# A change to a kernel

A Trainium2 kernel in raw Bass. Each change is traced through the code before it is run; then its result is given, and at the end why.

## The inputs

The reference program's inputs, by name, type and shape:

~~~text
L0_attn_x: float32 [4, 512, 512]
L0_attn_Wq: float32 [512, 16, 32]
L0_attn_bq: float32 [16, 32]
L0_attn_Wk: float32 [512, 16, 1]
L0_attn_bk: float32 [16, 1]
L0_attn_Wv: float32 [512, 16, 1]
L0_attn_bv: float32 [16, 1]
L0_ffn_weight: float32 [512, 512]
L0_ffn_bias: float32 [512]
L0_ffn_centroids: float32 [64, 512]
L0_ffn_assignments: int32 [512]
L0_c: float32 [4, 512]
L0_wmod: float32 [512, 3072]
L1_attn_w_q: float32 [512, 4096]
L1_attn_w_k: float32 [512, 1024]
L1_attn_w_v: float32 [512, 1024]
L1_attn_w_o: float32 [4096, 512]
L1_ffn_gate_wq: int32 [1792, 512]
L1_ffn_gate_scale: float32 [1792]
L1_ffn_up_wq: int32 [1792, 512]
L1_ffn_up_scale: float32 [1792]
L1_ffn_down_wq: int32 [512, 1792]
L1_ffn_down_scale: float32 [512]
L1_c: float32 [4, 512]
L1_wmod: float32 [512, 3072]
~~~

## The kernel

This version passes the check below. Parts that the changes do not touch are left out, as marked.

~~~python
from contextlib import ExitStack
import concourse.bass as bass
from concourse import mybir
ALU = mybir.AluOpType
ACT = mybir.ActivationFunctionType
AX = mybir.AxisListType
F32 = mybir.dt.float32
F32R = mybir.dt.float32r
BF16 = mybir.dt.bfloat16
I32 = mybir.dt.int32
P = 128
EPS = 1e-5
# ... lines 13 to 17 left out
def adaln_two_blocks(nc, x, Wq, bq, Wk, bk, Wv, bv, ffn_w, ffn_b, cent, assign, c0, wmod0,
                     w_q, w_k, w_v, w_o, gate_wq, gate_s, up_wq, up_s, down_wq, down_s, c1, wmod1, out):
    B, S, D = x.shape
    DC = D // P
    TB = S // P
    NT = B * TB
# ... lines 24 to 26 left out
    HD = P
    NQ = w_q.shape[1] // HD
    NKV = w_k.shape[1] // HD
    GQ = NQ // NKV
    F = gate_wq.shape[0]
    FC = F // P
    QSCALE = float(HD) ** -0.5
    PAIR = 2
    assert D == 512 and S == 512 and E0 * H0 == D and GQ * HD == D and F % P == 0
    x_t = x.rearrange("b (t p) d -> b p t d", p=P)
    out_t = out.rearrange("b (t p) d -> b p t d", p=P)
    mid = nc.dram_tensor("x_mid", [B, S, D], F32, kind="Internal").ap()
    mid_t = mid.rearrange("b (t p) d -> b p t d", p=P)
    att = nc.dram_tensor("attended", [B, S, D], F32, kind="Internal").ap()
    att_t = att.rearrange("b (t p) d -> b p t d", p=P)
    ctx = ExitStack()
    with ctx:
        names = [0]
        def sb(stack, name, shape, dt):
            names[0] += 1
            return stack.enter_context(nc.sbuf_tensor(f"{name}_{names[0]}", shape, dt))
        def sem(name):
            names[0] += 1
            return ctx.enter_context(nc.semaphore(f"{name}_{names[0]}"))
        ps = ctx.enter_context(nc.psum_tensor("ps", [P, 8, 512], F32))
        ident = sb(ctx, "ident", [P, P], F32)
        ident_b = sb(ctx, "ident_b", [P, P], BF16)
        mod = [sb(ctx, f"mod{layer}", [P, NM, B], F32) for layer in range(2)]
        mv_2 = sb(ctx, "mv_2", [P, NT, 2], F32)
        rstd_2 = sb(ctx, "rstd_2", [P, NT], F32)
        def gate_rows(pe, bank, layer, which, b):
            for c in range(DC):
                col = mod[layer][:, DC * which + c, b:b + 1].to_broadcast([P, P])
                last = nc.tensor.transpose(ps[:, bank, c * P:(c + 1) * P], col, ident[:])
            return last
        def mod_rows(bank, layer, wm, cT, column):
            for k in range(DC):
                last = nc.tensor.matmul(ps[0:B, bank, :], cT[:, layer, k, :], wm[:, k, column:column + D],
                                        start=(k == 0), stop=(k == DC - 1))
            return last
        def mods_finish(link, layer, turned_mods, first, end, tmp):
            m = mod[layer]
# ... lines 69 to 79 left out
        def tile_stats(link, xt, stats, mv):
            for t in range(TB):
                last = nc.vector.bn_stats(stats[:, t, :], xt[:, t, :])
# ... lines 83 to 87 left out
        def normalise(link, xt, mv, std, xh):
            link(nc.vector.reciprocal(std[:], std[:]))
            for t in range(TB):
                last = nc.vector.tensor_scalar(xh[:, t, :], xt[:, t, :], mv[:, t, 0:1], std[:, t:t + 1],
                                               ALU.subtract, ALU.mult)
            return last
        def turn_chunk(bank, xh, c):
            for t in range(TB):
                last = nc.tensor.transpose(ps[:, bank, t * P:(t + 1) * P], xh[:, t, c * P:(c + 1) * P], ident[:])
            return last
        def modulate(dst, bank, layer, scale, shift, c, b):
# ... lines 99 to 111 stand in the diff
            sp.dma_start(wk_in[:], wk_v[:, :, bass.ts(g, HD)]).then_inc(kv_in, 16)
            sp.dma_start(wv_in[:], wv_v[:, :, bass.ts(g, HD)]).then_inc(kv_in, 16)
        l0 = ExitStack()
        with l0:
            X = sb(l0, "X", [P, NT, D], F32)
            w_in = sb(l0, "w_in", [P, DC, D], F32)
            cen_in = sb(l0, "cen_in", [NCL, D], F32)
            bias_r = sb(l0, "bias_r", [P, D], F32)
            asg = sb(l0, "asg", [NCL, D], I32)
            ld_ffn = sem("ld_ffn")
            a = ExitStack()
            with a:
                wm0 = sb(a, "wm0", [P, DC, 6 * D], F32)
                wm1_b = sb(a, "wm1_b", [P, DC, 2 * D], F32)
# ... lines 126 to 132 stand in the diff
                bcat = sb(a, "bcat", [P, 3 * E0], F32)
                stats = sb(a, "stats", [P, TB, 6], F32)
                mv = sb(a, "mv", [P, TB, 2], F32)
                std = sb(a, "std", [P, TB], F32)
                xh = sb(a, "xh", [P, TB, D], F32)
                hT = sb(a, "hT", [P, DC, S], F32)
# ... lines 139 to 143 left out
                ld_c, ld_w, ld_b = (sem(n) for n in ("ld_c", "ld_w", "ld_b"))
                ld_wm = [sem(f"ld_wm{k}") for k in range(6)]
                ld_x = [sem(f"ld_x{b}") for b in range(B)]
                consts, silu_done, ct_turned, ct_copied = (sem(n) for n in ("consts", "silu", "ct_turned", "ct_copied"))
                rows_full, rows_copied, mods_ps, mods_done, chain = (sem(n) for n in (
                    "rows_full", "rows_copied", "mods_ps", "mods_done", "chain"))
                mrow = sb(a, "mrow", [B, 2, D], F32)
                var_done, std_done, xh_done, turned, hT_done = (sem(n) for n in ("var", "std", "xh", "turned", "hT"))
                projected, logits, ex_done, upd_done, wcat_done = (sem(n) for n in ("projected", "logits", "ex", "upd", "wcat"))
                gates_ps, x1_done = sem("gates_ps"), sem("x1")
                BANK_R, BANK_T, BANK_P, BANK_G = 0, 2, 6, 7
                turned_mods = [ps[:, BANK_P, TB * 3 * E0 + k * NM * B:TB * 3 * E0 + (k + 1) * NM * B] for k in range(2)]
                at_c = TB * 3 * E0 + 2 * NM * B
                turned_c = ps[:, BANK_P, at_c:at_c + 2 * DC * B]
                MODS = [(layer, v) for layer in range(2) for v in range(6)]
                MODS_BEHIND = {0: range(3, 5), 1: range(5, 7), 2: range(7, 10), 3: range(10, 12)}
                with nc.Block() as block:
                    @block.sync
                    def _(sp):
                        for layer, c in enumerate((c0, c1)):
                            sp.dma_start(c_in[:, layer, :], c).then_inc(ld_c, 16)
                        sp.dma_start(X[:, 0:TB, :], x_t[0]).then_inc(ld_x[0], 16)
# ... lines 166 to 175 left out
                        for b in range(1, B):
                            if b < 3:
                                load_wm(wm0[:, :, 2 * D * b:2 * D * (b + 1)], wmod0, b, ld_wm[b])
                            sp.dma_start(X[:, b * TB:(b + 1) * TB, :], x_t[b]).then_inc(ld_x[b], 16)
# ... lines 180 to 194 left out
                        pool.wait_ge(consts, 2)
                        nc.gpsimd.tensor_copy(ident_b[:], ident[:]).then_inc(consts, 1)
                        for b in range(B):
                            Xb = X[:, b * TB:(b + 1) * TB, :]
                            pool.wait_ge(upd_done, b + 1)
                            nc.gpsimd.tensor_tensor(Xb, Xb, upd[:], ALU.add).then_inc(x1_done, 1)
# ... lines 201 to 207 stand in the diff
                            act.wait_ge(var_done, b + 1)
                            nc.scalar.activation(std[:], mv[:, :, 1], ACT.Sqrt).then_inc(std_done, 1)
                        def transposed(b):
                            if b == 0:
                                act.wait_ge(mods_done, 1)
                            else:
# ... lines 214 to 217 left out
                        def copy_rows(m):
# ... lines 219 to 221 left out
                            nc.scalar.activation(mrow[:, m % 2, :], ps[0:B, BANK_R + m % 2, :], ACT.Copy).then_inc(rows_copied, 1)
# ... lines 223 to 236 left out
                    def _(dve):
# ... lines 238 to 242 left out
                        def statistics(b):
                            dve.wait_ge(ld_x[b], 16)
# ... lines 245 to 247 left out
                        def normal(b):
# ... lines 249 to 251 left out
                            normalise(link, X[:, b * TB:(b + 1) * TB, :], mv, std, xh).then_inc(xh_done, 1)
# ... lines 253 to 302 left out
                        mods_finish(link, 0, turned_mods[0], MOD_SB, 6, tmp_g)
                        mods_finish(link, 1, turned_mods[1], 0, 6, tmp_g)
                    @block.tensor
                    def _(pe):
                        pe.wait_ge(consts, 2)
                        pe.wait_ge(silu_done, 1)
# ... lines 309 to 315 stand in the diff
                            pe.wait_ge(xh_done, b + 1)
                            for c in range(DC):
                                if b >= 1:
                                    pe.wait_ge(hT_done, DC * (b - 1) + c + 1)
                                turn_chunk(BANK_T + c, xh, c).then_inc(turned, 1)
                        def make_rows(m):
                            layer, which = MODS[m]
# ... lines 323 to 325 left out
                            wm, first = (wm0, 0) if layer == 0 else (wm1_a, 0) if which < 4 else (wm1_b, 4)
                            mod_rows(BANK_R + m % 2, layer, wm, cT, D * (which - first)).then_inc(rows_full, 1)
                        def turn_rows(m):
                            layer, which = MODS[m]
                            pe.wait_ge(rows_copied, m + 1)
                            for c in range(DC):
                                k = (which * DC + c) * B
                                last = nc.tensor.transpose(turned_mods[layer][:, k:k + B], mrow[:, m % 2, c * P:(c + 1) * P],
# ... lines 334 to 364 left out
            f = ExitStack()
            with f:
# ... lines 367 to 372 left out
                xh = sb(f, "xh", [P, TB, D], F32)
                hT = sb(f, "hT", [P, DC, S], F32)
                hP = [sb(f, f"hP{i}", [P, 2, DC, S], F32R) for i in range(2)]
# ... lines 376 to 386 left out
                clid = sb(f, "clid", [NCL, 1], I32)
# ... lines 388 to 395 left out
                names_ = ("chain", "var", "std", "xh", "turned", "hT", "hi", "lo", "cen_ps", "cenT", "w_ps", "wf", "w_hi",
                          "w_lo", "lgps", "lg", "ex", "iota", "zeroed", "bias_hi", "bias", "top_done", "top_ps", "selb", "rsel_ps",
                          "rsel", "gate_ps", "gsel", "dense", "drained", "u_done", "x2", "stored",
                          "var_2", "std_2", "rstd_2", "xh_2", "turned_2", "hf_2", "hi_2", "lo_2")
                s = {n: sem("f_" + n) for n in names_}
                BANK_L, BANK_X = 0, 1
                BANK_T, BANK_D = 2, 6
                hf2 = [hT[:], xh[:]]
                with nc.Block() as block:
                    @block.sync
                    def _(sp):
                        for t in range(NT):
                            sp.wait_ge(s["x2"], t + 1)
                            sp.dma_start(mid_t[t // TB][:, t % TB, :], X[:, t, :]).then_inc(s["stored"], 16)
                        sp.wait_ge(s["stored"], 16 * NT)
# ... lines 411 to 426 left out
                    def _(act):
                        def root(b):
                            act.wait_ge(s["var"], b + 1)
                            nc.scalar.activation(std[:], mv[:, :, 1], ACT.Sqrt).then_inc(s["std"], 1)
                        def transposed(b):
                            if b >= 1:
                                act.wait_ge(s["lgps"], b)
                                act.wait_ge(s["lo"], DC * b)
# ... lines 435 to 440 left out
                        def drain(t):
# ... lines 442 to 444 left out
                            nc.scalar.activation(dense[:, t, :], ps[:, BANK_D + t % 2, :], ACT.Copy).then_inc(s["drained"], 1)
                        act.wait_ge(s["cen_ps"], 1)
                        nc.scalar.activation(cenT[:], ps[:, BANK_X, 0:DC * NCL].rearrange("p (c k) -> p c k", c=DC),
                                             ACT.Copy).then_inc(s["cenT"], 1)
                        for c in range(DC):
                            act.wait_ge(s["w_ps"], c + 1)
                            nc.scalar.activation(wf[:, c, :], ps[:, BANK_T + c, :], ACT.Copy).then_inc(s["wf"], 1)
                            nc.scalar.activation(wT[0][:, c, :], ps[:, BANK_T + c, :], ACT.Copy).then_inc(s["w_hi"], 1)
                            if c == 1:
                                root(0)
                        nc.scalar.activation(bias_hi[:], bias_r[0:ROW_LO + 1, :], ACT.Copy).then_inc(s["bias_hi"], 1)
                        act.wait_ge(s["zeroed"], 1)
                        nc.scalar.activation(bias_p[0:1, :], bias_r[0:1, :], ACT.Copy).then_inc(s["bias"], 1)
# ... lines 458 to 468 left out
                        nc.scalar.activation(rsel[:], ps[:, BANK_L, :], ACT.Copy).then_inc(s["rsel"], 1)
                        for i in range(PAIR):
                            tiles = slice(TB * i, TB * (i + 1))
                            act.wait_ge(s["var_2"], i + 1)
                            nc.scalar.activation(rstd_2[:, tiles], mv_2[:, tiles, 1], ACT.Sqrt).then_inc(s["std_2"], 1)
                            act.wait_ge(s["rstd_2"], i + 1)
                            for t in range(TB * i, TB * (i + 1)):
                                last = nc.scalar.activation(xh[:, t % TB, :], X[:, t, :], ACT.Identity, bias=shift[:, t:t + 1],
                                                            scale=rstd_2[:, t:t + 1])
                            last.then_inc(s["xh_2"], 1)
                            for c in range(DC):
# ... lines 480 to 483 left out
                                modulate(hA[0][:, c, i * S:(i + 1) * S], BANK_T + c, 1, MOD_CA, MOD_SA, c, i).then_inc(s["hi_2"], 1)
                        tiles = slice(TB * PAIR, NT)
                        act.wait_ge(s["var_2"], PAIR + 1)
                        nc.scalar.activation(rstd_2[:, tiles], mv_2[:, tiles, 1], ACT.Sqrt).then_inc(s["std_2"], 1)
                    @block.vector
                    def _(dve):
# ... lines 490 to 496 left out
                        def normal(b):
# ... lines 498 to 500 left out
                            normalise(link, X[:, b * TB:(b + 1) * TB, :], mv, std, xh).then_inc(s["xh"], 1)
# ... lines 502 to 511 left out
                        for b in range(B):
                            for c in range(DC):
                                dve.wait_ge(s["hi"], DC * b + c + 1)
                                nc.vector.tensor_tensor(hP[1][:, b % 2, c, :], hT[:, c, :], hP[0][:, b % 2, c, :].bitcast(F32),
                                                        ALU.subtract).then_inc(s["lo"], 1)
                            if b + 1 < B:
                                dve.wait_ge(s["xh"], b + 1)
# ... lines 519 to 560 left out
                        def inverse_2(i):
                            tiles = slice(TB * i, TB * (i + 1))
                            dve.wait_ge(s["std_2"], i + 1)
                            link(nc.vector.reciprocal(rstd_2[:, tiles], rstd_2[:, tiles]))
                            nc.vector.scalar_tensor_tensor(shift[:, tiles], mv_2[:, tiles, 0], -1.0, rstd_2[:, tiles],
                                                           ALU.mult, ALU.mult).then_inc(s["rstd_2"], 1)
                        def lows_2(i):
                            for c in range(DC):
                                dve.wait_ge(s["hi_2"], DC * i + c + 1)
                                nc.vector.tensor_tensor(hA[1][:, c, i * S:(i + 1) * S], hT[:, c, :],
                                                        hA[0][:, c, i * S:(i + 1) * S].bitcast(F32), ALU.subtract) \
# ... lines 572 to 589 left out
                        link(nc.vector.reciprocal(rstd_2[:, TB * PAIR:], rstd_2[:, TB * PAIR:]))
                    @block.tensor
                    def _(pe):
# ... lines 593 to 601 left out
                        def turn(b):
                            pe.wait_ge(s["xh"], b + 1)
                            for c in range(DC):
# ... lines 605 to 608 left out
                                turn_chunk(BANK_T + c, xh, c).then_inc(s["turned"], 1)
                        def linear(t):
# ... lines 611 to 616 left out
                            if r == 0:
                                pe.wait_ge(s["lo"], DC * (b + 1))
# ... lines 619 to 654 left out
                        for i in range(PAIR):
                            pe.wait_ge(s["xh_2"], i + 1)
                            for c in range(DC):
                                if i >= 1:
                                    pe.wait_ge(s["hi_2"], c + 1)
                                turn_chunk(BANK_T + c, xh, c).then_inc(s["turned_2"], 1)
        a = ExitStack()
        with a:
            NP = PAIR * TB
# ... lines 664 to 672 left out
            JOBS = ["V0", "K0", "Q0", "K1", "Q1", "V1"] + [f"Q{u}" for u in range(2, UNITS)] + \
                   [f"W{t}" for t in range(NP)]
            NJ = len(JOBS)
# ... lines 676 to 687 left out
            acc = sb(a, "acc", [P, NP, D], F32)
            wq_v = w_q.rearrange("(c p) n -> p c n", p=P)
            wo_v = w_o.rearrange("(g h p) n -> g p h n", p=P, h=GQ)
            wo_ld = sem("wo_ld")
            qkv_split, wo_split = sem("qkv_split"), sem("wo_split")
# ... lines 693 to 695 left out
            waits_seen = sem("waits_seen")
# ... lines 697 to 710 left out
            at = ExitStack()
            with at:
                with ExitStack() as early:
                    rows_1 = sb(early, "rows_1", [P, TB, D], F32)
                    hf = sb(early, "hf", [P, PAIR, DC, S], F32)
                kT = [sb(at, f"kT{i}", [P, PAIR, S], F32R) for i in range(2)]
                oT = [sb(at, f"oT{i}", [P, PAIR, GQ, S], F32R) for i in range(2)]
                vT = sb(at, "vT", [P, S], F32)
                V = [sb(at, f"V{i}", [P, PAIR, TB - 1, HD], F32R) for i in range(2)]
                qT = [sb(at, f"qT{i}", [P, 2, S - P], F32R) for i in range(2)]
# ... lines 721 to 729 left out
                job_full = sem("job_full")
                job_hi, kq_ready, v_copied = (sem(n) for n in ("job_hi", "kq_ready", "v_copied"))
                s_full, max_done, exp_done, rinv_done, p_ready = (sem(n) for n in (
                    "s_full", "max_done", "exp_done", "rinv_done", "p_ready"))
                t_full, t_hi, t_ready = (sem(n) for n in ("t_full", "t_hi", "t_ready"))
                o_full, o_hi, o_ready = (sem(n) for n in ("o_full", "o_hi", "o_ready"))
                w_hi, acc_done, cleared = (sem(n) for n in ("w_hi", "acc_done", "cleared"))
                gate_r = sb(at, "gate_r", [P, B, D], F32)
                mask = sb(at, "mask", [P, TB * P], F32)
                masked = sem("masked")
                gates_full, gates_copied, gated = (sem(n) for n in ("gates_full", "gates_copied", "gated"))
                n_xh, n_turned, n_hf, n_hi, n_lo = (sem("n_" + n) for n in ("xh", "turned", "hf", "hi", "lo"))
                ld_x = [sem(f"ld_x{i}") for i in range(PAIR)]
                stored = [sem(f"stored{t}") for t in range(NP)]
# ... lines 744 to 752 left out
                def full(g, name):
                    return NJ * g + (JOB[name] + 2)
# ... lines 755 to 758 left out
                def left(g, j):
                    name = JOBS[j]
                    if j < 0:
                        return acc_done, NP * g + (NP + j + 1)
                    if name[0] == "W":
                        return acc_done, NP * g + (NP + int(name[1:]) + 1)
# ... lines 765 to 767 left out
                with nc.Block() as block:
                    @block.sync
                    def _(sp):
                        for pair in range(B // PAIR):
                            if pair == 0:
                                load_q(sp, 0)
                            with sp.Fori(NKV * pair, NKV * (pair + 1)) as g:
                                sp.wait_ge(wo_split, GQ * g + GQ)
                                sp.dma_start(wo_in[:], wo_v[bass.ds(g % NKV, 1)].rearrange("g p h n -> p (g h) n")).then_inc(wo_ld, 16)
                                sp.wait_ge(qkv_split, NSPL * g + NSPL)
                                load_kv(sp, (g + 1) % NKV)
                                load_q(sp, (g + 1) % NKV)
                            for t in range(NP):
                                sp.wait_ge(gated, NP * pair + t + 1)
                                sp.dma_start(att_t[PAIR * pair + t // TB][:, t % TB, :], acc[:, t, :]).then_inc(stored[t], 16)
                        for t in range(NP):
                            sp.wait_ge(stored[t], 16 * (B // PAIR))
                    @block.gpsimd
                    def _(pool):
# ... lines 787 to 796 left out
                        for t in range(NP):
                            nc.gpsimd.memset(acc[:, t, :], 0.0).then_inc(cleared, 1)
                        pool.wait_ge(cleared, NP)
                        pool.sem_inc(wo_split, GQ)
                        for pair in range(B // PAIR):
                            with pool.Fori(NKV * pair, NKV * (pair + 1)) as g:
                                pool.wait_ge(wo_ld, 16 * g + 16)
                                pool.wait_ge(job_full, NJ * g + 1)
# ... lines 805 to 812 left out
                                split_qkv(pool, w_hi, HIS * g + HIS, lambda n: pool.wait_ge(job_full, full(g, last_use[n])))
                            for t in range(NP):
                                pool.wait_ge(acc_done, NP * NKV * (pair + 1) + t + 1)
# ... lines 816 to 818 left out
                            if pair + 1 < B // PAIR:
                                for t in range(NP):
                                    pool.wait_ge(stored[t], 16 * (pair + 1))
                                    nc.gpsimd.memset(acc[:, t, :], 0.0).then_inc(cleared, 1)
                    @block.tensor
                    def _(pe):
                        pe.sem_inc(job_full, 1)
                        for b in range(B):
                            gate_rows(pe, BANK_G[b], 1, MOD_GA, b).then_inc(gates_full, 1)
                        for pair in range(B // PAIR):
                            heads = NKV * pair
                            if pair >= 1:
# ... lines 831 to 833 left out
                                for i in range(PAIR):
                                    pe.wait_ge(n_xh, PAIR * (pair - 1) + i + 1)
                                    if i == 1:
                                        pe.wait_ge(acc_done, NP * heads + NP)
# ... lines 838 to 844 left out
                            with pe.Fori(NKV * pair, NKV * (pair + 1)) as g:
# ... lines 846 to 849 left out
                                def project(name, w, cols, b):
                                    bank = job_bank(name)
                                    for c in range(DC):
                                        for n, (i, k) in enumerate(((0, 0), (0, 1), (1, 0))):
                                            last = nc.tensor.matmul(ps[:, bank, :], w[i][:, c, cols],
                                                                    hT[k][:, c, b * S:(b + 1) * S],
                                                                    start=(c == 0 and n == 0), stop=(c == DC - 1 and n == 2))
                                    last.then_inc(job_full, 1)
# ... lines 858 to 909 left out
                                def out_project(t):
# ... lines 911 to 920 left out
                                    last.then_inc(job_full, 1)
# ... lines 922 to 955 left out
                                for t in range(TB, NP):
                                    out_project(t)
                    @block.scalar
                    def _(act):
                        def load_rows(pair):
                            nc.scalar.dma_start(probs_flat, mid_t[PAIR * pair]).then_inc(ld_x[0], 16)
                            nc.scalar.dma_start(rows_1[:], mid_t[PAIR * pair + 1]).then_inc(ld_x[1], 16)
                        act.sem_inc(exp_done, TB)
                        for b in range(B):
                            act.wait_ge(gates_full, b + 1)
                            nc.scalar.activation(gate_r[:, b, :], ps[:, BANK_G[b], :], ACT.Copy).then_inc(gates_copied, 1)
                        for pair in range(B // PAIR):
                            if pair >= 1:
                                act.wait_ge(t_full, NTJ * NKV * pair)
# ... lines 970 to 974 left out
                            with act.Fori(NKV * pair, NKV * (pair + 1)) as g:
                                def hi(name, dst, first, scale=1.0):
                                    j = JOB[name]
                                    act.wait_ge(job_full, full(g, JOBS[j]))
                                    bank = ps[:, BANK_J + j % 2, :]
                                    nc.scalar.activation(first, bank[:, 0:P], ACT.Copy, scale=scale)
                                    nc.scalar.activation(dst, bank[:, S - dst.shape[-1]:], ACT.Copy, scale=scale).then_inc(job_hi, 1)
                                def v_copy(b):
                                    j = JOB[f"V{b}"]
                                    act.wait_ge(job_full, full(g, JOBS[j]))
                                    nc.scalar.activation(vT[:], ps[:, BANK_J + j % 2, :], ACT.Copy).then_inc(v_copied, 1)
# ... lines 986 to 992 left out
                                def turned_hi(name, dst, col, single=None, single_col=0):
                                    act.wait_ge(t_full, turned(g, name))
                                    bank = ps[:, BANK_T + TJOB[name] % 2, :]
                                    if single is not None:
                                        nc.scalar.activation(single, bank[:, single_col:single_col + P], ACT.Copy)
                                    nc.scalar.activation(dst, bank[:, col:col + dst.shape[-1]], ACT.Copy).then_inc(t_hi, 1)
# ... lines 999 to 1016 left out
                                for u in range(UNITS):
                                    if u + 1 < UNITS:
                                        exps(u + 1)
                                    t_part(u, 0)
                                    t_part(u, 1)
                                    if u in STEP_Q:
                                        hi_q(STEP_Q[u])
                                    t_part(u, 2)
                                    act.wait_ge(o_full, UNITS * g + (u + 1))
# ... lines 1026 to 1031 stand in the diff
                        dve.sem_inc(o_ready, 1)
                        dve.sem_inc(acc_done, NP)
                        dve.wait_ge(masked, 2)
                        for pair in range(B // PAIR):
                            for i in range(PAIR if pair >= 1 else 0):
                                dve.wait_ge(ld_x[i], 16 * pair)
                                for t in range(TB):
                                    n = (PAIR * pair + i) * TB + t
                                    last = nc.vector.tensor_scalar(rows(i, t), rows(i, t), mv_2[:, n, 0:1], rstd_2[:, n:n + 1],
                                                                   ALU.subtract, ALU.mult)
                                last.then_inc(n_xh, 1)
                            for i in range(PAIR if pair >= 1 else 0):
                                for c in range(DC + 1):
                                    n = DC * (PAIR * (pair - 1) + i) + c
                                    if c < DC:
                                        dve.wait_ge(n_hf, n + 1)
                                        nc.vector.tensor_copy(hT[0][:, c, i * S:(i + 1) * S], hf[:, i, c, :]).then_inc(n_hi, 1)
                                    if c >= 1:
                                        dve.wait_ge(n_hi, n)
                                        nc.vector.tensor_tensor(hT[1][:, c - 1, i * S:(i + 1) * S], hf[:, i, c - 1, :],
                                                                hT[0][:, c - 1, i * S:(i + 1) * S].bitcast(F32),
                                                                ALU.subtract).then_inc(n_lo, 1)
                            with dve.Fori(NKV * pair, NKV * (pair + 1)) as g:
                                def lo(name, dst, hi_part, done, scale=1.0):
                                    j = JOB[name]
                                    dve.wait_ge(job_hi, NKQ * g + (KQ_JOBS.index(name) + 1))
                                    nc.vector.scalar_tensor_tensor(dst, ps[:, BANK_J + j % 2, S - dst.shape[-1]:], scale, hi_part.bitcast(F32),
                                                                   ALU.mult, ALU.subtract).then_inc(done, 1)
                                def lo_kq(name, dst, hi_part, scale=1.0):
                                    lo(name, dst, hi_part, kq_ready, scale)
# ... lines 1062 to 1089 left out
                                def add_out(t):
                                    j = JOB[f"W{t}"]
                                    dve.wait_ge(job_full, full(g, JOBS[j]))
# ... lines 1093 to 1116 left out
                                    nc.vector.tensor_tensor(oT[1][:, u // GQ, u % GQ, :], ps[:, BANK_V, :],
                                                            oT[0][:, u // GQ, u % GQ, :].bitcast(F32), ALU.subtract) \
                                        .then_inc(o_ready, 1)
                                    if u == 0:
                                        v_part(1)
                                for t in range(TB, NP):
                                    add_out(t)
# ... lines 1124 to 1194 stand in the diff
                    with sp.Fori(1, B) as n:
                        nxt = (n + 1) % B
                        sp.wait_ge(s["st"], 16 * TB * n)
                        sp.dma_start(xt[:, bass.ds((n + 1) % 2, 1)].rearrange("p k t d -> p (k t) d"),
                                     mid_t[bass.ds(nxt, 1)].rearrange("b p t d -> p (b t) d")).then_inc(s["ld_x"], 16)
                        for t in range(TB):
                            sp.wait_ge(s["x3"], TB * n + (TB + t - 1))
                            sp.dma_start(at[:, t % 2, :], att_t[bass.ds(nxt, 1), :, t, :].rearrange("b p d -> p (b d)")) \
                                .then_inc(ld_at[t % 2], 16)
                        for t in range(TB):
                            sp.wait_ge(s["y"], TB * n + (t + 1))
                            sp.dma_start(out_t[bass.ds(n, 1), :, t, :].rearrange("b p d -> p (b d)"),
                                         xt[:, bass.ds(n % 2, 1), t, :].rearrange("p k d -> p (k d)")).then_inc(s["st"], 16)
                    sp.wait_ge(s["st"], 16 * TB * B)
                @block.gpsimd
                def _(pool):
                    def add_attention(n, slot):
                        for t in range(TB):
                            pool.wait_ge(s["ld_x"], 16 * n + 32)
                            pool.wait_ge(ld_at[t % 2], 32 * n + 16 * (t // 2 + 1))
                            pool.sem_inc(waits_seen, 1)
                            x_ = xt[:, slot, t, :].rearrange("p k d -> p (k d)")
                            nc.gpsimd.tensor_tensor(x_, x_, at[:, t % 2, :], ALU.add).then_inc(s["x3"], 1)
                    add_attention(0, slice(1, 2))
                    with pool.Fori(1, B) as n:
                        add_attention(n, bass.ds((n + 1) % 2, 1))
# ... lines 1221 to 1230 stand in the diff
                    def modulated(r, b):
                        for c in range(DC):
                            act.wait_ge(s["turned"], DC * r + (c + 1))
                            act.wait_ge(s["lo"], DC * r + (c + 1))
                            bias = mod[1][:, DC * MOD_SB + c, bass.ds(b, 1)]
                            scale = mod[1][:, DC * MOD_CB + c, bass.ds(b, 1)]
# ... lines 1237 to 1239 left out
                    def batch(n, first):
                        for j in range(FC):
                            act.wait_ge(s["gate"], FC * n + (j + 1))
                            act.wait_ge(s["hid"], FC * n + (j + 1))
                            nc.scalar.activation(sg[:, j % 2, :], ps[:, 2 * (j % 2), :], ACT.Silu,
                                                 scale=gsc[:, j:j + 1]).then_inc(s["sg"], 1)
                            if first and j + AHEAD < FC:
                                for q in range(3 * (j + AHEAD), 3 * (j + AHEAD) + 3):
                                    cast(q)
                            act.wait_ge(s["hid"], FC * n + (j + 3))
                            nc.scalar.activation(hd[0][:, j, :], hid[:, j % 2, :], ACT.Copy).then_inc(s["hhi"], 1)
                            if j == J_ROOT:
# ... lines 1252 to 1263 stand in the diff
                @block.vector
                def _(dve):
                    def statistics(r, tile, t):
                        dve.wait_ge(s["x3"], TB * r + (t + 1))
                        nc.vector.bn_stats(stats[:, t, :], tile).then_inc(s["stat"], 1)
                    def variances(r):
# ... lines 1270 to 1276 left out
                    def normal(r, tiles, dst):
# ... lines 1278 to 1280 left out
                        for t in range(TB):
                            nc.vector.tensor_scalar(dst[:, t, :], tiles(t), mv[:, t, 0:1], std[:, t:t + 1],
                                                    ALU.subtract, ALU.mult).then_inc(s["xh"], 1)
                    def lows(r):
                        for c in range(DC):
                            dve.wait_ge(s["hi"], DC * r + (DC + c + 1))
                            nc.vector.tensor_tensor(hT[1][:, c, :], hf[:, c % 2, :], hT[0][:, c, :].bitcast(F32),
                                                    ALU.subtract).then_inc(s["lo"], 1)
                    def prepare(q):
                        j = q // 3
                        dve.wait_ge(s["w_turned"], q + 1)
                        bank = ps[:, BANK_W + q % 3, 0:D // 2].bitcast(BF16)
                        if q % 3 < 2:
                            nc.vector.tensor_copy((gw, uw)[q % 3][:, :, j * P:(j + 1) * P],
                                                  bank.rearrange("p (c o) -> p c o", c=DC)).then_inc(s["prepped"], 1)
                        else:
                            nc.vector.tensor_copy(dw[:, j, :], bank).then_inc(s["prepped"], 1)
                    def batch(n, first, here, other):
                        for j in range(FC):
                            q = FC * n + j
                            dve.wait_ge(s["up"], q + 1)
                            dve.wait_ge(s["sg"], q + 1)
                            dve.wait_ge(s["hlo"], q + 1)
                            nc.vector.scalar_tensor_tensor(hid[:, j % 2, :], ps[:, 2 * (j % 2) + 1, :], usc[:, j:j + 1],
                                                           sg[:, j % 2, :], ALU.mult, ALU.mult).then_inc(s["hid"], 1)
                            if first and j + AHEAD < FC:
                                for w in range(3 * (j + AHEAD), 3 * (j + AHEAD) + 3):
                                    prepare(w)
                            dve.wait_ge(s["hhi"], q + 1)
                            nc.vector.tensor_tensor(hd[1][:, j, :], hid[:, j % 2, :], hd[0][:, j, :].bitcast(F32),
                                                    ALU.subtract).then_inc(s["hlo"], 1)
# ... lines 1312 to 1315 left out
                        normal(n + 1, other, xh)
                        for t in range(TB):
                            q = TB * n + t
                            dve.wait_ge(s["down"], q + 1)
                            gate = dgb[:, bass.ds(n, 1), :].rearrange("p b d -> p (b d)")
                            nc.vector.tensor_tensor(yt[:, t % 2, :], gate, ps[:, t, :], ALU.mult).then_inc(s["yt"], 1)
                            dve.wait_ge(s["yt"], q + 1)
                            nc.vector.tensor_tensor(here(t), here(t), yt[:, t % 2, :], ALU.add).then_inc(s["y"], 1)
                            if t == 0:
                                lows(n + 1)
                    dve.sem_inc(s["hid"], 2)
                    dve.sem_inc(s["lo"], 2)
                    dve.sem_inc(s["hlo"], 1)
                    dve.wait_ge(s["ld_x"], 16)
                    dve.wait_ge(ld_at_first, 16)
                    for t in range(TB + 1):
                        if t < TB:
                            nc.vector.tensor_tensor(xt[:, 0, t, :], xt[:, 0, t, :], at_first[:, t, :], ALU.add).then_inc(s["x3"], 1)
                        if t >= 1:
                            statistics(0, xt[:, 0, t - 1, :], t - 1)
# ... lines 1336 to 1338 left out
                    normal(0, lambda t: xt[:, 0, t, :], xt[:, 1])
# ... lines 1340 to 1342 left out
                    dve.wait_ge(s["ld_dsc"], 16)
                    for b in range(B):
                        dve.wait_ge(s["gates"], b + 1)
                        nc.vector.tensor_tensor(dgb[:, b, :], dsc[:], ps[:, b, :], ALU.mult).then_inc(s["dgb"], 1)
                    dve.wait_ge(ld_s, 32)
                    batch(0, True, lambda t: xt[:, 0, t, :], lambda t: xt[:, 1, t, :])
                    with dve.Fori(1, B) as n:
                        def tile(k):
                            return lambda t: xt[:, bass.ds((n + k) % 2, 1), t, :].rearrange("p k d -> p (k d)")
                        batch(n, False, tile(0), tile(1))
                @block.tensor
                def _(pe):
                    def turn(r, src):
                        pe.wait_ge(s["xh"], TB * r + TB)
# ... lines 1357 to 1359 left out
                    def turn_weights(q):
                        pe.wait_ge(s["cast"], q + 1)
                        if q >= 3:
                            pe.wait_ge(s["prepped"], q - 2)
                        bank = ps[:, BANK_W + q % 3, 0:D // 2].bitcast(BF16)
                        for c in range(DC):
                            last = nc.tensor.transpose(bank[:, c * P:(c + 1) * P], wb[:, q % WB, c * P:(c + 1) * P], ident_b[:])
                        last.then_inc(s["w_turned"], 1)
                    def down(n, t):
                        pe.wait_ge(s["hlo"], FC * n + FC)
                        for j in range(FC):
                            if j == FC - 1:
                                pe.wait_ge(s["hlo"], FC * n + (FC + 1))
                            for h in range(2):
                                last = nc.tensor.matmul(ps[:, t, :], hd[h][:, j, t * P:(t + 1) * P], dw[:, j, :],
                                                        start=(j == 0 and h == 0), stop=(j == FC - 1 and h == 1))
                        last.then_inc(s["down"], 1)
                    def batch(n, first):
                        for j in range(FC):
                            if j == 0:
                                pe.wait_ge(s["lo"], DC * n + (DC + 2))
                            if first:
                                pe.wait_ge(s["prepped"], 3 * j + 3)
                                if j < 2:
                                    pe.wait_ge(s["dgb"], 2 * j + 2)
                            elif j < 2:
                                pe.wait_ge(s["y"], TB * n + (2 * j + 2 - TB))
                            pe.wait_ge(s["hid"], FC * n + (j + 1))
                            for w, bank, done in ((gw, 2 * (j % 2), "gate"), (uw, 2 * (j % 2) + 1, "up")):
# ... lines 1389 to 1393 left out
                            if first and j + AHEAD < FC:
                                for q in range(3 * (j + AHEAD), 3 * (j + AHEAD) + 3):
                                    turn_weights(q)
                        down(n, 0)
                        if first:
                            pe.wait_ge(s["prepped"], NW)
                        turn(n + 1, xh)
                        for t in range(1, TB):
                            down(n, t)
                    for b in range(B):
                        gate_rows(pe, b, 1, MOD_GB, b).then_inc(s["gates"], 1)
                    for q in range(3):
                        turn_weights(q)
                    pe.wait_ge(s["prepped"], 3)
                    turn(0, xt[:, 1])
# ... lines 1409 to 1434 left out
~~~

## The check

Each version is built for the chip and then run in the instruction-level simulator with its race detector on. The run must end, and the outputs must be finite and agree with the reference within bounds. A version can fail by a data race, a semaphore race, a deadlock, NaN or inf, wrong values, a read of memory that it has not written, or a refusal by the build. The simulator fills memory that was never written with NaN and refuses most reads of bytes that still belong to an earlier tile. The race detector takes semaphore waits and drains, with what follows from them, as order. Queue order serves between TensorE's matmuls and transposes, except in the row-tile case below; on another engine it does not order a compute instruction's write after an earlier compute instruction's read, whatever the distance. It also counts as data races, when nothing orders them, two engines on one PSUM bank and 32-partition quadrant, reads included; two matmuls from different row tiles of one tiling mode into one bank and quadrant; and two Pool instructions in which different Q7 cores both read or both write the same 16 partitions, the cores being counted from each operand's start partition. A wait on an engine's compute instruction covers its earlier compute instructions. Most reads of SBUF or PSUM bytes last written under another tensor's name are refused, padding included.

## Change 1, to the kernel above

~~~diff
--- before.py
+++ after.py
@@ -99,13 +99,34 @@
             return nc.scalar.activation(dst, ps[:, bank, :], ACT.Identity,
                                         bias=mod[layer][:, DC * shift + c, b:b + 1],
                                         scale=mod[layer][:, DC * scale + c, b:b + 1])
+        WB = 4
+        wb = sb(ctx, "wb", [P, WB, D], BF16)
         with ExitStack() as early:
             wm1_a = sb(early, "wm1_a", [P, DC, 4 * D], F32)
+        with ExitStack() as late:
+            xt = sb(late, "xt", [P, 2, TB, D], F32)
+            xh_m = sb(late, "xh_m", [P, TB, D], F32)
+            at_first = sb(late, "at_first", [P, TB, D], F32)
+        raw = xh_m[:].bitcast(I32)
         second = ctx.enter_context(ExitStack())
         hA = [sb(second, f"hA{i}", [P, DC, PAIR * S], F32R) for i in range(2)]
         wk_in = sb(second, "wk_in", [P, DC, HD], F32)
         wv_in = sb(second, "wv_in", [P, DC, HD], F32)
         kv_in, q_in = sem("kv_in"), sem("q_in")
+        ld_raw = [sem(f"ld_raw{k}") for k in range(WB)]
+        ld_xm, ld_at_first, cast_done = sem("ld_xm"), sem("ld_at_first"), sem("cast_done")
+        g_v = gate_wq.rearrange("(j p) i -> j p i", p=P)
+        u_v = up_wq.rearrange("(j p) i -> j p i", p=P)
+        d_v = down_wq.rearrange("(o p) (j i) -> j p o i", p=P, i=P)
+        def load_weights(dma, q):
+            j, slot = q // 3, q % WB
+            if q % 3 < 2:
+                dma(raw[:, slot, :], (g_v, u_v)[q % 3][j]).then_inc(ld_raw[slot], 16)
+            else:
+                dma(raw[:, slot, :].rearrange("p (o i) -> p o i", i=P), d_v[j]).then_inc(ld_raw[slot], 16)
+        def cast_weights(act, q):
+            act.wait_ge(ld_raw[q % WB], 16 * (q // WB + 1))
+            nc.scalar.activation(wb[:, q % WB, :], raw[:, q % WB, :], ACT.Copy).then_inc(cast_done, 1)
         wk_v = w_k.rearrange("(c p) n -> p c n", p=P)
         wv_v = w_v.rearrange("(c p) n -> p c n", p=P)
         def load_kv(sp, g):
@@ -126,7 +147,6 @@
                 cT = sb(a, "cT", [P, 2, DC, B], F32)
                 tmp_g = sb(a, "tmp_g", [P, 2, DC, B], F32)
                 c_in = sb(a, "c_in", [B, 2, D], F32)
-                c_act = sb(a, "c_act", [B, 2, D], F32)
                 wq_in = sb(a, "wq_in", [P, DC, D], F32)
                 wcat = sb(a, "wcat", [P, DC, 3 * E0], F32)
                 bq_in = sb(a, "bq_in", [P, D], F32)
@@ -201,7 +221,7 @@
                     @block.scalar
                     def _(act):
                         act.wait_ge(ld_c, 32)
-                        nc.scalar.activation(c_act[:], c_in[:], ACT.Silu).then_inc(silu_done, 1)
+                        nc.scalar.activation(c_in[:], c_in[:], ACT.Silu).then_inc(silu_done, 1)
                         act.wait_ge(ct_turned, 1)
                         nc.scalar.activation(cT[:], turned_c.rearrange("p (l c b) -> p l c b", l=2, b=B), ACT.Copy).then_inc(ct_copied, 1)
                         def root(b):
@@ -309,7 +329,7 @@
                         for layer in range(2):
                             for c in range(DC):
                                 k = (layer * DC + c) * B
-                                last = nc.tensor.transpose(turned_c[:, k:k + B], c_act[:, layer, c * P:(c + 1) * P],
+                                last = nc.tensor.transpose(turned_c[:, k:k + B], c_in[:, layer, c * P:(c + 1) * P],
                                                            ident[0:B, 0:B])
                         last.then_inc(ct_turned, 1)
                         def turn(b):
@@ -1026,6 +1046,17 @@
                                     nc.scalar.activation(oT[0][:, u // GQ, u % GQ, :], ps[:, BANK_V, :], ACT.Copy).then_inc(o_hi, 1)
                                     if u == 0:
                                         v_part(1)
+                        act.wait_ge(job_full, NJ * NKV * (B // PAIR) + 1 - NP)
+                        for q in range(3):
+                            load_weights(nc.scalar.dma_start, q)
+                        nc.scalar.dma_start(xt[:, 0], mid_t[0]).then_inc(ld_xm, 16)
+                        for t in range(TB):
+                            act.wait_ge(stored[t], 16)
+                        nc.scalar.dma_start(at_first[:], att_t[0]).then_inc(ld_at_first, 16)
+                        load_weights(nc.scalar.dma_start, 3)
+                        nc.scalar.activation(rstd_2[:, 0:1], rstd_2[:, 0:1], ACT.Sqrt)
+                        for q in range(WB):
+                            cast_weights(act, q)
                     @block.vector
                     def _(dve):
                         dve.sem_inc(t_ready, 2)
@@ -1124,71 +1155,58 @@
         second.close()
         f = ExitStack()
         with f:
+            sb(f, "kept_xt", [P, 2, TB, D], F32)
+            sb(f, "kept_xh", [P, TB, D], F32)
+            with ExitStack() as early:
+                sb(early, "kept_at", [P, TB, D], F32)
+                dsc = sb(early, "dsc", [P, D], F32)
+            hd = [sb(f, f"hd{i}", [P, FC, S], F32R) for i in (1, 0)][::-1]
             gw = sb(f, "gw", [P, DC, F], F32R)
             uw = sb(f, "uw", [P, DC, F], F32R)
             dw = sb(f, "dw", [P, FC, D], F32R)
             gsc = sb(f, "gsc", [P, FC], F32)
             usc = sb(f, "usc", [P, FC], F32)
             dgb = sb(f, "dgb", [P, B, D], F32)
-            xt = sb(f, "xt", [P, 2, TB, D], F32)
             at = sb(f, "at", [P, 2, D], F32)
             stats = sb(f, "stats", [P, TB, 6], F32)
             mv = sb(f, "mv", [P, TB, 2], F32)
             std = sb(f, "std", [P, TB], F32)
-            xh = sb(f, "xh", [P, TB, D], F32)
+            xh = xh_m
             hT = [sb(f, f"hT{i}", [P, DC, S], F32R) for i in range(2)]
             sg = sb(f, "sg", [P, 2, S], F32)
             hid = sb(f, "hid", [P, 2, S], F32)
-            with ExitStack() as early:
-                at_first = sb(early, "at_first", [P, TB, D], F32)
-                dsc = sb(early, "dsc", [P, D], F32)
-            hd = [sb(f, f"hd{i}", [P, FC, S], F32R) for i in (1, 0)][::-1]
-            WB = 4
-            wb = sb(f, "wb", [P, WB, D], BF16)
             hf, yt = sg, hid
-            raw = xh[:].bitcast(I32)
             s = {n: sem("m_" + n) for n in ("x3", "stat", "stat_seen", "agg", "var", "std", "rstd", "xh", "turned", "hf", "hi",
-                                            "lo", "gate", "up", "sg", "hid", "hhi", "hlo", "down", "yt", "y", "cast",
-                                            "w_turned", "prepped", "gates", "dgb", "ld_dsc", "ld_x", "st")}
+                                            "lo", "gate", "up", "sg", "hid", "hhi", "hlo", "down", "yt", "y",
+                                            "w_turned", "prepped", "gates", "dgb", "ld_dsc", "st")}
             ld_s = sem("ld_s")
-            ld_raw = [sem(f"ld_raw{k}") for k in range(WB)]
+            s["ld_x"], s["cast"] = ld_xm, cast_done
             ld_at = [sem(f"ld_at{k}") for k in range(2)]
-            ld_at_first = sem("ld_at_first")
             BANK_T, BANK_W = 4, 5
             J_STAT, J_ROOT = 6, 12
             NW = 3 * FC
             AHEAD = 2
-            g_v = gate_wq.rearrange("(j p) i -> j p i", p=P)
-            u_v = up_wq.rearrange("(j p) i -> j p i", p=P)
-            d_v = down_wq.rearrange("(o p) (j i) -> j p o i", p=P, i=P)
             with nc.Block() as block:
                 @block.sync
                 def _(sp):
-                    sp.dma_start(xt[:, 0], mid_t[0]).then_inc(s["ld_x"], 16)
-                    sp.dma_start(at_first[:], att_t[0]).then_inc(ld_at_first, 16)
-                    def load_weights(q):
-                        if q >= WB:
-                            sp.wait_ge(s["cast"], q - WB + 1)
-                        j, slot = q // 3, q % WB
-                        if q % 3 < 2:
-                            sp.dma_start(raw[:, slot, :], (g_v, u_v)[q % 3][j]).then_inc(ld_raw[slot], 16)
-                        else:
-                            sp.dma_start(raw[:, slot, :].rearrange("p (o i) -> p o i", i=P), d_v[j]).then_inc(ld_raw[slot], 16)
-                    for q in range(WB):
-                        load_weights(q)
+                    def next_weights(q):
+                        sp.wait_ge(s["cast"], q - WB + 1)
+                        load_weights(sp.dma_start, q)
+                    for q in range(WB, 2 * WB):
+                        next_weights(q)
                     sp.dma_start(dsc[:], down_s.rearrange("(o d) -> o d", o=1).to_broadcast([P, D])).then_inc(s["ld_dsc"], 16)
                     with nc.allow_non_contiguous_dma("scales with the hidden width on partitions"):
                         sp.dma_start(gsc[:], gate_s.rearrange("(j p) -> p j", p=P)).then_inc(ld_s, 16)
                         sp.dma_start(usc[:], up_s.rearrange("(j p) -> p j", p=P)).then_inc(ld_s, 16)
-                    for q in range(WB, NW // 3):
-                        load_weights(q)
+                    for q in range(2 * WB, NW // 3):
+                        next_weights(q)
                     sp.wait_ge(s["turned"], DC)
                     sp.dma_start(xt[:, 1], mid_t[1]).then_inc(s["ld_x"], 16)
                     for t in range(TB):
                         sp.wait_ge(s["x3"], TB + t - 1)
                         sp.dma_start(at[:, t % 2, :], att_t[1][:, t, :]).then_inc(ld_at[t % 2], 16)
                     for q in range(NW // 3, NW):
-                        load_weights(q)
+                        next_weights(q)
                     for t in range(TB):
                         sp.wait_ge(s["y"], t + 1)
                         sp.dma_start(out_t[0][:, t, :], xt[:, 0, t, :]).then_inc(s["st"], 16)
@@ -1221,10 +1239,8 @@
                 @block.scalar
                 def _(act):
                     def cast(q):
-                        act.wait_ge(ld_raw[q % WB], 16 * (q // WB + 1))
-                        if q >= WB:
-                            act.wait_ge(s["w_turned"], q - WB + 1)
-                        nc.scalar.activation(wb[:, q % WB, :], raw[:, q % WB, :], ACT.Copy).then_inc(s["cast"], 1)
+                        act.wait_ge(s["w_turned"], q - WB + 1)
+                        cast_weights(act, q)
                     def root(r):
                         act.wait_ge(s["var"], r + 1)
                         nc.scalar.activation(std[:], mv[:, :, 1], ACT.Sqrt).then_inc(s["std"], 1)
@@ -1252,12 +1268,11 @@
                                 root(n + 1)
                         modulated(n + 1, (n + 1) % B)
                     act.sem_inc(s["hi"], DC)
-                    for q in range(WB):
-                        cast(q)
                     root(0)
                     for q in range(WB, 3 * AHEAD):
                         cast(q)
                     modulated(0, 0)
+                    act.wait_ge(ld_s, 32)
                     batch(0, True)
                     with act.Fori(1, B) as n:
                         batch(n, False)
~~~

### Trace

1. Hunks in diff order.
   - Top level: `wb` (4·512·2 B = 4 KiB per partition) becomes permanent. `xt`, `xh_m` and `at_first` go in a closed stack `late`. `raw` is now a view of `xh_m`. Semaphores `ld_raw`, `ld_xm`, `ld_at_first` and `cast_done` move up, with `load_weights` and `cast_weights`.
   - First block: `c_act` goes, Silu works in place on `c_in`, and the PE transposes `c_in`.
   - Attention block, ACT tail: a `job_full` wait, three weight loads, `xt[:, 0]`, four `stored` waits, `at_first`, the fourth weight load, a Sqrt on `rstd_2[:, 0:1]`, four casts.
   - MLP allocations: `kept_xt`, `kept_xh`, `kept_at` placeholders; `hd` moves ahead of `gw`.
   - MLP sync queue: first loads removed; `next_weights` from q = 4.
   - MLP ACT: `cast` starts at q = 4; new `act.wait_ge(ld_s, 32)`.

2. Addresses. After `late` closes, `second` starts at the same base. `xt` is 2·4·512·4 = 16 KiB, `xh_m` 8 KiB and `at_first` 8 KiB, 32 KiB together. `hA` is 2·(4·1024·4) = 32 KiB. So `xt` lies on `hA[0]`, and `xh_m` and `at_first` on `hA[1]`; `wk_in` starts just past them. After `second.close()`, `kept_xt`, `kept_xh` and `kept_at` reserve 16 + 8 + 8 KiB from that same base. The handles and reservations coincide, and nothing live in the MLP lands on `xt` or `xh_m`.

3. Silu in place. `act.wait_ge(ld_c, 32)` covers both c loads, and the PE waits on `silu_done` before `c_in[:, layer, ...]`. The partitions, dtype and shape equal those of `c_act`. No printed line rewrites `c_in` afterwards. Space there: `c_act` was 2·512·4 = 4 KiB and `wb` is 4 KiB, a zero balance.

4. Is `hA` still being read when the ACT tail overwrites it? `job_full` starts at 1 and gains NJ per group. With G = NKV·(B // PAIR), the last projection has index NJ−NP−1 in group G−1. `full` gives NJ·(G−1) + (NJ−NP−1) + 2 = NJ·G + 1 − NP, exactly the awaited constant. W jobs are the last NP entries of `JOBS`, and `out_project` reads no projection input. The binding of attention's `hT` is left out; its `hT[k][:, c, b * S:(b + 1) * S]` shape is that of `hA`.

5. Other users of those bytes. DVE writes `hT[0]` and `hT[1]` and reads `hT[0]` before each `n_lo` increment. The projections consume both halves, and the printed PE lines omit the `n_lo` wait. Provided the projection inputs are synchronised, those DVE accesses come before `job_full`, and ACT inherits them. Only the PE's projections read the region afterwards. A wait on the last projection covers earlier matmuls, so the DMA writes are ordered.

6. Source data. `mid_t[0]` was finished in an earlier block with `sp.wait_ge(s["stored"], 16 * NT)`. For `att_t[0]`, t = 0..3 of pair 0 are its four tiles, each on its own `stored[t]`. Could a later pair's store help meet 16? Pool's `pool.wait_ge(stored[t], 16 * (pair + 1))` precedes the clearing of `acc[:, t, :]` for the next pair, and the next store of that tile follows its accumulation. So 16 means the first store has landed. Later stores target other batches, so no DRAM overlap arises.

7. Deadlock in the tail? ACT has finished every `t_part` by then. The remaining W jobs are produced by the PE and consumed by DVE's `add_out`; neither printed path needs ACT. The `stored` waits concern pair 0, already past. The casts wait on `ld_raw[0..3]` ≥ 16, whose DMAs ACT has just issued.

8. Sqrt on `rstd_2[:, 0:1]`. DVE reads `rstd_2[:, n:n + 1]` with n = (PAIR·pair + i)·TB + t, starting at 8 for pair 1. Column 0 served pair 0 in the earlier block. It holds a positive reciprocal, so the result is finite and unused. Columns are disjoint, so there is no race with DVE.

9. Names and contents. `raw` is a bitcast of `xh_m`, and each slot's 512 words are filled: 512 for gate and up, 4·128 for down. `xt[:, 0]` and `at_first` are filled under the names DVE reads. `xt[:, 1]` is written by DVE's `normal(0, ...)` before `turn(0, xt[:, 1])`. The `kept_*` names are never accessed.

10. Weight ring in the MLP. `cast_done` is 4 at entry. `next_weights(4)` needs 1 and `next_weights(7)` needs 4, both met; the slots were read already. Cast 4 waits `w_turned` ≥ 1 and `ld_raw[0]` ≥ 32. The PE turns 0 to 2 from the finished casts. Load 8 needs cast count 5, given by ACT's cast 4. A middle trip, q = 20: load waits cast 17, cast waits `w_turned` 17 and `ld_raw[0]` 96. The last, q = NW−1, keeps the same distance of four. No cycle appears.

11. Removed waits. The old `cast` had the `ld_raw` wait, kept in `cast_weights`; the `q >= WB` guard is no longer needed because `cast` is called only from 4. The ACT `ld_s` wait is fed by the two scale loads, queued behind loads 4..7, which are not blocked. It cannot stall.

12. `hd[1]` overlays `at_first` and `dsc`. DVE's additions increment `x3`, and `statistics` waits for each, so those reads complete first. `dsc` reads increment `dgb`; the PE waits on it before the early gate and up matmuls, DVE waits on `up`, and only then writes `hd[1]`. The `dsc` load itself falls on `wk_in`, last used in the preceding block; Pool's `split_qkv` consumes the prefetch there, though its body is left out.

13. Later `xh` use: DVE writes `xh` after preparing all weights, each behind `w_turned`, hence behind all casts of `raw`. Reload of `xt[:, 1]` still waits `turned` ≥ DC. MLP space holds the same tensors as before. The middle phases grow by 4 KiB; their totals cannot be formed from printed lines.

14. No fault follows from printed lines. The riskiest access is the DMA into `hA`'s bytes while attention runs, closed by `act.wait_ge(job_full, NJ * NKV * (B // PAIR) + 1 - NP)`. Residual risk is space in the left-out phases. The forecast is a pass.

Verdict before the run: it passes the check (chance of passing: 83 in 100).

### Result

The version passed the check.

## Why change 1 passed

A near version failed with a data race:

~~~text
RaceCondition: Single-core race (core 0)
READ(gsc_239) without proper synchronization with prior op WRITE(gsc_239) that updates ld_s_277 to 16, but this READ only waited on ld_s_277 >= 0. The prior op is SDMA packets on HWDGE queue of SP (qSPDynamicHW) engines 0,1,2,3,4,5,6,7,8,9,10,11,12,13,14,15 (#126 on engine 0).
Prior Instruction I-5539 :  SP DMACopy out=[dt.float32@gsc_239_set:[[14, 128], [1, 14], [1, 1]]] in=[dt.float32@in_L1_ffn_gate_scale_dram_set:[[1, 128], [128, 14], [1, 1]]] queue=qSPDynamicHW mode=Copy oob_is_err=True cce_op=AluOpType.bypass single_packet=False ant_dge_precooked=True  update:S[ld_s_277]+=16
[cut]
~~~

From that version to this one:

~~~diff
--- before.py
+++ after.py
@@ -1273,4 +1273,5 @@
                         cast(q)
                     modulated(0, 0)
+                    act.wait_ge(ld_s, 32)
                     batch(0, True)
                     with act.Fori(1, B) as n:
~~~

The easy place to break was the read of `gsc` in the first `nc.scalar.activation(sg[:, j % 2, :], ps[:, 2 * (j % 2), :], ACT.Silu, scale=gsc[:, j:j + 1])`. In the earlier kernel the scale loads stood before weight load 4 on SP's queue. ACT's `cast(4)` and `cast(5)` waited on later loads, whose completions likely also covered `gsc`: the Trainium skill's DMA page says an increment lands only after every earlier write from that SDMA engine, and the message lists all 16 engines.

The change issues loads 4 to 7 first, then `dsc`, `gsc`, `usc`. Before `batch(0, True)` ACT casts only 4 and 5, whose loads now precede the scales. DVE's `dve.wait_ge(ld_s, 32)` does not help: the Silu's `hid` wait for 1 is met by `dve.sem_inc(s["hid"], 2)`, and the printed waits behind `gate` name no `ld_s`. `act.wait_ge(ld_s, 32)` covers both scale loads; SP issues them without needing ACT to go further.

The near version lacks only that line. Its message names the write of `gsc` by SP's DMA and a read that "only waited on ld_s_277 >= 0". The reading instruction is cut off; it is likely the first Silu.

On a chip. No chip run of this version is shown, and a pass in the simulator leaves that open.

The trace in hindsight. The forecast was right. Step 11 came nearest: it shows that the new `ld_s` wait cannot stall, but never asks why it is needed, and no step traces the reordering of the scale loads against casts 4 and 5. The trace's reason for passing, step 4, recounts correctly: NJ·(G−1) + (NJ−NP−1) + 2 = NJ·G + 1 − NP. Step 10's values 17, 17 and 96 for q = 20 also hold. Steps 4 and 5 rested on the left-out binding of `hT` and the unseen `n_lo` wait, step 12 on the unseen body of `split_qkv`, and step 13 left the space total open; the pass settles these for the checker.

To carry over. When DMA loads are reordered on one queue, list each reader that had no wait of its own and was covered only by waiting for a later load; after the move, each that is no longer covered so needs a wait that covers its load, such as one on its own load's semaphore, as was added for ACT's read of `gsc`.
